# A change to a kernel

A Trainium2 kernel in raw Bass. Each change is traced through the code before it is run; then its result is given, and at the end why.

## The inputs

From the reference program:

~~~python
kernel_name = 'mk_conv_seq_d2_conv_nchw512_r4_d43c47'
~~~

The reference program's inputs, by name, type and shape:

~~~text
x: float32 [2, 128, 56, 56]
L0_conv_w_qs: float32 [128, 128]
L0_conv_b_qs: float32 [128]
L0_conv_w_vs: float32 [128, 128]
L0_conv_b_vs: float32 [128]
L0_conv_mix_w: float32 [2, 16]
L0_conv_w_out: float32 [128, 128]
L0_conv_bn_gamma: float32 [128]
L0_conv_bn_beta: float32 [128]
L1_conv_gamma: float32 [1, 128, 1, 1]
L1_conv_w_qkv: float32 [384, 128]
L1_conv_w_out: float32 [128, 128]
L1_conv_cpb_w0: float32 [32, 2]
L1_conv_cpb_b0: float32 [32]
L1_conv_cpb_w1: float32 [32, 32]
L1_conv_cpb_b1: float32 [32]
L1_conv_cpb_w2: float32 [8, 32]
L1_conv_cpb_b2: float32 [8]
~~~

## The kernel

This version passes the check below. Parts that the changes do not touch are left out, as marked.

~~~python
import numpy as np
import concourse.bass as bass
from concourse import mybir
from contextlib import ExitStack
F32, F16, BF16 = mybir.dt.float32, mybir.dt.float16, mybir.dt.bfloat16
ALU, ACT, AX = mybir.AluOpType, mybir.ActivationFunctionType, mybir.AxisListType
NB, C, H, W = 2, 128, 56, 56
N = H * W
HP = H // 2
NP = HP * HP
QB = 8 * W
ROWS8 = H // 8
QT = 2 * W
TILES = QB // QT
QT0 = 128
HD = 16
D = 2 * H - 1
DR = D + 1
TROWS = 4
# ... lines 20 to 28 left out
QW, KW, VW, OW, BV, BQ, BK, WG = 0, 256, 512, 576, 704, 768, 770, 772
C_ID, C_SEL, C_FLIP, C_ONE, C_QM, C_KM, C_MEAN, C_EPS, CW = 0, 128, 132, 188, 189, 191, 193, 321, 322
S_W0Y, S_W0X, S_W1, S_W2, S_B0, S_B1, S_B2, S_WQ, S_BQ, S_GBN, S_BETA, S_GLN, SW = (
    0, 128, 256, 384, 512, 513, 514, 515, 643, 644, 645, 646, 647)
B_SUM, B_MEAN, B_LOG, B_TOP, B_EXP, B_DEN, B_GBN, BW = 0, 2, 4, 20, 28, 44, 52, 53
A_Q, A_K, AW = 0, 2, 4
NET = [(step - depth, depth) for step in range(ROUNDS + 2) for depth in (2, 1, 0) if 0 <= step - depth < ROUNDS]
# ... lines 36 to 42 stand in the diff
    def __init__(self, i):
        self.i = i
        self.biased = i >= FIRST1
        groups = GROUPS1 if self.biased else GROUPS0
        k = i - FIRST1 if self.biased else i
        self.group = i // ROWS8
        self.b, self.g, self.u = k // (groups * ROWS8), k // ROWS8 % groups, k % ROWS8
        self.tiles = 28 if self.biased else 7
        self.keys = 128 if self.biased else QT
        if self.biased:
            self.work = [(p, t, c) for p in range(2) for t in range(TILES) for c in range(7)]
# ... lines 54 to 58 left out
    def queries(self, t):
        return QT0 // 2 if self.u == ROWS8 - 1 and t == 3 else QT0
UNITS = [Unit(i) for i in range(FIRST1 + NB * GROUPS1 * ROWS8)]
BASE = [0]
for unit in UNITS:
    BASE.append(BASE[-1] + unit.tiles)
STEPS = [(unit, kt) for unit in UNITS for kt in range(unit.tiles)]
# ... lines 66 to 83 stand in the diff
    STAGES.append(stages(unit.i))
def at_stage(stage, s):
    return [i for i, steps in enumerate(STAGES) if steps[stage] == s]
class Plan:
    def __init__(self):
        self.pairs = {(s, w): [] for s in range(-PRE, LAST + POST) for w in "ab"}
# ... lines 90 to 93 left out
    def start(self, i):
        return BASE[i] if i >= 0 else -7
    def window(self, unit):
        first, end = self.start(unit.i - 1) - 1, BASE[unit.i] - 1
        if not unit.biased and 0 < unit.u < ROWS8 - 1:
            return (first, end - 1) if unit.u % 2 else (first - 1, end)
        return first - (not unit.biased and unit.u > 0), end
    def deal_pairs(self):
        for unit in UNITS:
# ... lines 103 to 105 left out
    def place_jobs(self):
# ... lines 107 to 111 left out
        for unit in UNITS:
# ... lines 113 to 116 left out
            if unit.biased:
                put(BASE[i] - 10 if i > FIRST1 else BASE[i] - 1, "a", "s", i, 0)
                put(BASE[i] - 1, "a", "s", i, 1)
            else:
                put(BASE[i] - 1, "b", "s", i, 0)
            put(STAGES[i]["projected"], "b", "o", i)
        for n in range(len(NET)):
            put(n, "b", "n", n)
        put(2, "b", "x", 0)
        put(4, "b", "x", 1)
# ... lines 127 to 133 stand in the diff
                continue
            before = range(BASE[first.i - 4], BASE[first.i - 2] + UNITS[first.i - 2].tiles - 3)
            todo = [("k", group, n, p) for n in range(7) for p in range(2)] + [("v", group, m) for m in range(4)]
            for k, job in enumerate(todo):
                put(before[k * len(before) // len(todo)], "b", *job)
        for b in range(NB):
            first = FIRST1 + b * GROUPS1 * ROWS8
            steps = range(BASE[first - 6], BASE[first - 4])
# ... lines 142 to 161 left out
    def last(self, kind, match):
        return max(self.nth[j] + 1 for j in self.order if j[0] in kind and match(j))
PLAN = Plan()
def bank_of(job):
    return RING0 + PLAN.ring[job] % RING
def build(nc, x, small, mixes, consts, wg0, wg1, out):
    ctx = ExitStack()
    with ctx:
        def sb(name, shape, dt=F32):
            return ctx.enter_context(nc.sbuf_tensor(name, shape, dt))
        def sem(name):
            return ctx.enter_context(nc.semaphore(name))
        src = [sb(f"src{b}", [C, N]) for b in range(NB)]
        xacc = sb("xacc", [C, NB * N])
        cst = sb("cst", [128, CW])
        sml = sb("sml", [128, SW])
        bar = sb("bar", [128, BW])
        pi = sb("pi", [128, 8])
        wg = [sb(f"wg{k}", [128, WG]) for k in range(2)]
        biases = [sb(f"biases{k}", [128, AW]) for k in range(2)]
        quarter = [sb(f"quarter{k}", [128, 3]) for k in range(2)]
        marks = sb("marks", [128, 4])
        keys = [sb(f"keys{k}", [128, 2, 28 * 128], F16) for k in range(2)]
        vals = [sb(f"vals{k}", [128, 28, 4, HD + 1]) for k in range(2)]
        q_stack = sb("q_stack", [128, 4, QB], F16)
        q_two = [sb(f"q_two{k}", [128, 2, QB], F16) for k in range(2)]
        projected = sb("projected", [128, 2, QB])
        high = sb("high", [128, QB], F16)
        eye16 = sb("eye16", [128, 128], F16)
        probs = sb("probs", [128, 3, 4, QB])
        junk = sb("junk", [QT, 4, QB], BF16)
        maxes0 = sb("maxes0", [QT0, 2, 4, 4, 2])
        maxes1 = sb("maxes1", [QT, 2, TILES, 2, 7])
# ... lines 195 to 202 stand in the diff
        bstage = sb("bstage", [128, 4, BROWS * W], F16)
        mstage = sb("mstage", [128, 2, 2, MROWS * W], BF16)
        P = ctx.enter_context(nc.psum_tensor("P", [128, 8, 512], F32))
        early = mstage[:, :, :, :].rearrange("p a s n -> p (a s n)").bitcast(F32)
        pooled = [early[:, 0:NP], early[:, 4100:4100 + NP]]
        mix = early[:, 800:800 + 1024]
        pos = early[:, 1824:1824 + 5 * DR].rearrange("p (a n) -> p a n", n=DR)
        tall = early[:, 2400:2400 + H * HP].rearrange("p (y x) -> p y x", x=HP)
        posq = early[:, 4000:4000 + 4 * ROUNDS]
        narrow = [early[:, 5000 + 256 * k:5256 + 256 * k].rearrange("p (a s j) -> p a s j", a=2, j=32) for k in range(2)]
        flat = bstage[:, :, :].rearrange("p s n -> p (s n)")
        tab_hi, tab_lo = flat[:, 0:ROUNDS * TC], flat[:, ROUNDS * TC:2 * ROUNDS * TC]
        tab_bf = flat[:, 2 * ROUNDS * TC:3 * ROUNDS * TC].bitcast(BF16)
        lots = flat[:, 3 * ROUNDS * TC:3 * ROUNDS * TC + 10 * 448].bitcast(F32).rearrange("p (a n) -> p a n", n=448)
# ... lines 217 to 222 stand in the diff
        t_lo = nc.dram_tensor("t_lo", (8, DR * D), F16)
# ... lines 224 to 231 stand in the diff
        cleared, xacc_made = sem("cleared"), sem("xacc_made")
        pool_steps, pooled_made = [sem("pool_steps0"), sem("pool_steps1")], sem("pooled_made")
        pos_made, pos_steps, logs_made = sem("pos_made"), sem("pos_steps"), sem("logs_made")
        net_mm, net_act, net_dve = sem("net_mm"), sem("net_act"), sem("net_dve")
        table_made, table_stored, spread = sem("table_made"), sem("table_stored"), sem("spread")
        sums_of_x, pi_mm, pi_act, pi_dve, pi_made = (
            sem("sums_of_x"), sem("pi_mm"), sem("pi_act"), sem("pi_dve"), sem("pi_made"))
        proj_made, copied, high_made, stacked = (sem(n) for n in ("proj_made", "copied", "high_made", "stacked"))
        vproj, vals_made = sem("vproj"), sem("vals_made")
        ln_mean, ln_cent, ln_sq, ln_var, ln_own, ln_inv, ln_done = (sem(n) for n in (
            "ln_mean", "ln_cent", "ln_sq", "ln_var", "ln_own", "ln_inv", "ln_done"))
# ... lines 243 to 250 stand in the diff
        mbias_in = [sem("mbias_in0"), sem("mbias_in1")]
        out_stored = sem("out_stored")
        ident = eye16[0:QT, 0:QT]
# ... lines 254 to 259 stand in the diff
            if job[0] == "q":
                unit = UNITS[job[1]]
                return src[unit.b][:, unit.u * QB:(unit.u + 1) * QB], job[2], QB
            first = UNITS[job[1] * ROWS8]
            if first.biased:
                return src[first.b][:, job[2] * QB:(job[2] + 1) * QB], job[3], QB
            return pooled[first.b][:, job[2] * HALF:(job[2] + 1) * HALF], 0, HALF
        def group_of(job):
            return UNITS[job[1]].group if job[0] in "qso" else job[1]
        def is_biased(group):
            return group >= NB * GROUPS0
        def loads(group):
            nth = group // 2 + 1
            return 16 * (5 * min(nth, NB * GROUPS0 // 2) + max(0, nth - NB * GROUPS0 // 2))
        def load_group(eng, group):
            k = group % 2
            if is_biased(group):
                eng.dma_start(wg[k][:, :], wg1[(group - NB * GROUPS0) % GROUPS1]).then_inc(wg_loaded[k], 16)
                return
            packed = wg0[group % GROUPS0]
            eng.dma_start(wg[k][:, :], packed).then_inc(wg_loaded[k], 16)
# ... lines 281 to 286 left out
        def _(sp):
            sp.dma_start(cst[:, :], consts).then_inc(small_loaded, 16)
            sp.dma_start(src[0][:, :], x[0]).then_inc(x_loaded[0], 16)
            sp.dma_start(sml[:, :], small).then_inc(small_loaded, 16)
            sp.wait_ge(blank, 1)
            for s in range(4):
                sp.dma_start(marks[32 * s:32 * s + 24, 0:3], consts[0:24, C_QM:C_KM + 1]).then_inc(marks_loaded, 16)
                sp.dma_start(marks[32 * s + 24:32 * s + 25, 3:4], consts[MAXROW:MAXROW + 1, C_ONE:C_ONE + 1])\
                    .then_inc(marks_loaded, 16)
            sp.dma_start(src[1][:, :], x[1]).then_inc(x_loaded[1], 16)
            sp.dma_start(mix, mixes).then_inc(mix_loaded, 16)
            sp.wait_ge(table_made, 3 * ROUNDS)
            for t, tab in ((t_hi, tab_hi), (t_lo, tab_lo), (t_bf, tab_bf)):
                for j in range(4):
                    dst = bass.AP(tensor=t, offset=j * TC, ap=[[DR * D, 8], [4 * TC, ROUNDS], [1, TC]])
                    rows = tab[32 * j:32 * j + 8, :].rearrange("h (r c) -> h r c", c=TC)
                    sp.dma_start(dst, rows).then_inc(table_stored, 16)
            sp.wait_ge(table_stored, 3 * 4 * 16)
            for h in range(8):
                base = h * DR * D
                for half, t in enumerate((t_hi, t_lo)):
# ... lines 308 to 318 stand in the diff
                rows = g_max[4 * unit.g + 2 * p:4 * unit.g + 2 * p + 2, :, unit.u * QB:unit.u * QB + MROWS * W]
                sp.dma_start(mstage[0:QT, p, :, :], rows.rearrange("s p n -> p s n")).then_inc(mbias_in[p], 16)
            def stage_rows(i, lo, hi, arrived):
                unit = UNITS[i]
                rows = g_bias[4 * unit.g:4 * unit.g + 4, :, unit.u * QB + lo * W:unit.u * QB + hi * W]
                sp.dma_start(bstage[0:QT, :, lo * W:hi * W], rows.rearrange("s p n -> p s n")).then_inc(arrived, 16)
            sp.wait_ge(proj_made, IDLE0)
            sp.wait_ge(vproj, NB * GROUPS0)
            stage_max(FIRST1, 0)
            stage_max(FIRST1, 1)
            stage_rows(FIRST1, SPLIT, BROWS, upper_in)
            stage_rows(FIRST1, 0, SPLIT, lower_in)
            for i in range(FIRST1 - 1, len(UNITS)):
                k = i - FIRST1
                if i >= FIRST1 and k:
                    sp.wait_ge(lower_free, k)
                    stage_rows(i, 0, SPLIT, lower_in)
                if i + 2 < len(UNITS):
                    sp.wait_ge(neg_made[0], FIRST1 + k + 2)
                    stage_max(i + 2, 0)
                if i >= FIRST1 and i + 1 < len(UNITS):
                    sp.wait_ge(upper_free, k + 1)
                    stage_rows(i + 1, SPLIT, BROWS, upper_in)
                if i + 2 < len(UNITS):
                    sp.wait_ge(neg_made[1], k + 2)
                    stage_max(i + 2, 1)
                if i > FIRST1 and UNITS[i - 1].g == GROUPS1 - 1:
                    unit = UNITS[i - 1]
                    sp.wait_ge(added, i)
# ... lines 348 to 350 left out
            sp.wait_ge(added, len(UNITS))
            sp.dma_start(out[unit.b][:, unit.u * QB:(unit.u + 1) * QB],
                         xacc[:, unit.b * N + unit.u * QB:unit.b * N + (unit.u + 1) * QB]).then_inc(out_stored, 16)
            sp.wait_ge(out_stored, NB * ROWS8 * 16)
        @block.gpsimd
        def _(pool):
            G = nc.gpsimd
# ... lines 358 to 360 left out
            G.memset(marks[:, :], 0.0).then_inc(blank, 1)
# ... lines 362 to 366 left out
            G.memset(vals0[0], 1.0)
            G.memset(vals0[1], 1.0).then_inc(cleared, 1)
            def scale_weights(group):
                k = group % 2
                pool.wait_ge(wg_loaded[k], loads(group))
                if is_biased(group):
                    qb, kb, n = wg[k][:, BQ:BQ + 2], wg[k][:, BK:BK + 2], 2
                    one = cst[:, C_ONE:C_ONE + 1]
                    G.tensor_scalar(wg[k][:, KW:KW + 256], wg[k][:, KW:KW + 256], HD ** -0.5, None, ALU.mult)
                else:
                    qb, kb, n = quarter[k][:, 0:1], quarter[k][:, 2:3], 1
                    one = marks[:, 3:4]
                    blocks = wg[k][:, QW:QW + 512].rearrange("c (s j) -> c s j", j=64)
                    G.tensor_scalar(narrow[k][:, 0, :, 0:24], blocks[:, 0:4, 0:24], 1.0, None, ALU.mult)
                    G.tensor_scalar(narrow[k][:, 1, :, 0:24], blocks[:, 4:8, 0:24], HD ** -0.5, None, ALU.mult)
                G.tensor_scalar(biases[k][:, A_Q:A_Q + n], qb, 1.0, None, ALU.mult)
                G.tensor_scalar(biases[k][:, A_K:A_K + n], kb, HD ** -0.5, one, ALU.mult, ALU.add).then_inc(wg_ready, 1)
            def weigh_output(group):
# ... lines 385 to 416 stand in the diff
                k, c = group % 2, "qk".index(job[0])
                mask = cst[:, (C_QM, C_KM)[c] + 1:(C_QM, C_KM)[c] + 2] if is_biased(group) else marks[:, 2 * c:2 * c + 1]
                f, h = projected[:, n % 2, 0:width], high[:, 0:width]
                pool.wait_ge(copied, n + 1)
                if n:
                    pool.wait_ge(stacked, n)
                G.tensor_scalar(h, f, mask, None, ALU.mult).then_inc(high_made, 1)
                if job[0] == "q":
# ... lines 425 to 446 stand in the diff
                own = pool_steps[1]
                pool.wait_ge(x_loaded[b], 16)
                pool.wait_ge(pooled_made, 1)
                G.tensor_tensor(tall, img[:, :, 0::2], img[:, :, 1::2], ALU.add).then_inc(own, 1)
                pool.wait_ge(own, 1)
                G.tensor_tensor(tall[:, :, 1:HP], tall[:, :, 1:HP], img[:, :, 1:W - 2:2], ALU.add).then_inc(own, 1)
                pool.wait_ge(own, 2)
                G.tensor_tensor(px, tall[:, 0::2, :], tall[:, 1::2, :], ALU.add).then_inc(own, 1)
                pool.wait_ge(own, 3)
                G.tensor_tensor(px[:, 1:HP, :], px[:, 1:HP, :], tall[:, 1:H - 2:2, :], ALU.add).then_inc(own, 1)
                pool.wait_ge(own, 4)
                G.tensor_scalar(pooled[b], pooled[b], 1.0 / 9.0, None, ALU.mult).then_inc(own, 1)
                pool.wait_ge(own, 5)
                G.tensor_scalar(px[:, 0, :], px[:, 0, :], 1.5, None, ALU.mult).then_inc(own, 1)
                pool.wait_ge(own, 6)
                G.tensor_scalar(px[:, :, 0], px[:, :, 0], 1.5, None, ALU.mult).then_inc(pooled_made, 1)
            pool.wait_ge(small_loaded, 32)
# ... lines 464 to 494 stand in the diff
            def free(job):
                n = PLAN.ring[job] - RING
                if n < 0:
                    return
                last = PLAN.order[n]
                count = PLAN.nth[last] + 1
                if last[0] == "c":
                    pe.wait_ge(max_done, count)
                elif last[0] in "qk":
                    pe.wait_ge(copied, count)
                elif last[0] == "v":
                    pe.wait_ge(vals_made, count)
                elif last[0] == "s":
                    pe.wait_ge(shifted, count)
                elif last[0] == "o":
                    pe.wait_ge(added, count)
                elif last[0] == "n":
                    pe.wait_ge(net_act, count)
                elif last[0] == "m":
# ... lines 514 to 520 left out
            def stacks_ready(unit, k):
                if k == 0:
                    pe.wait_ge(stacked, 1 + max(PLAN.nth["q", unit.i, int(unit.biased)],
                                                PLAN.last("k", lambda j: j[1] == unit.group) - 1))
                elif not unit.biased and unit.u < ROWS8 - 1 and k == 6:
                    pe.wait_ge(stacked, 1 + PLAN.nth["q", unit.i + 1, 0])
# ... lines 527 to 546 left out
            def scores(s, p, final=True):
# ... lines 548 to 551 left out
                if kt == 0:
                    pe.wait_ge(shifted, 1 + PLAN.nth["s", unit.i, p if unit.biased else 0])
                for r in range(2):
# ... lines 555 to 558 left out
                    else:
                        rows = slice(32 * (2 * p + r), 32 * (2 * p + r) + 25)
                        last = mm(P[0:QT, 2 * p + r, 0:QB], keys0[unit.group % 2][rows, kt * QT:(kt + 1) * QT],
                                  q_two[unit.i % 2][rows, 0, :], start=True, stop=True, skip_group_check=True)
                if not unit.biased and final:
                    last.then_inc(st_made, 1)
            def biases(s, p):
# ... lines 566 to 571 left out
                for r in range(2):
                    for e in range(2):
                        at = (H - 1 - 2 * kt - e) * W
                        last = mm(P[64 * e:64 * e + W, 2 * p + r, 0:QB], flip[:, :],
                                  bstage[0:QT, 2 * p + r, at:at + QB], start=False, stop=True, skip_group_check=True)
                last.then_inc(st_made, 1)
            def values(s):
                unit, kt = STEPS[s]
                pe.wait_ge(exp_done, 2 * s + 2)
                if kt == 0:
                    pe.wait_ge(vals_made, PLAN.last("v", lambda j: j[1] == unit.group))
                    if unit.i:
                        pe.wait_ge(sums_made, unit.i)
                kr = unit.keys
                table = vals[unit.group % 2] if unit.biased else vals0[unit.group % 2]
                for h in range(4):
                    last = mm(P[32 * h:32 * h + HD + 1, PV, 0:QB], table[0:kr, kt, h, :], probs[0:kr, s % 3, h, :],
                              start=kt == 0, stop=kt == unit.tiles - 1, skip_group_check=True)
                    if h == 0 and unit.biased and kt == 16:
                        last.then_inc(upper_free, 1)
                    if h == 0 and unit.biased and kt == unit.tiles - 1:
                        last.then_inc(lower_free, 1)
                last.then_inc(pv_done, 1)
            def project(job):
                tokens, p, width = stack_source(job)
                group = group_of(job)
                first = UNITS[group * ROWS8]
# ... lines 599 to 604 left out
                pe.wait_ge(wg_ready, group + 1)
                if first.biased:
                    pe.wait_ge(ln_done, ROWS8 * (first.b + 1))
                elif job[0] == "k":
                    pe.wait_ge(pooled_made, first.b + 1)
                else:
                    pe.wait_ge(x_loaded[first.b], 16)
# ... lines 612 to 614 left out
            def project_values(job):
                _, group, m = job
                first = UNITS[group * ROWS8]
                if first.biased:
                    pe.wait_ge(ln_done, ROWS8 * (first.b + 1))
                else:
                    pe.wait_ge(pooled_made, first.b + 1)
                free(job)
                tokens = src[first.b] if first.biased else pooled[first.b]
                for slot in range(7):
                    for e in range(2 if first.biased else 1):
                        rows = W if first.biased else QT
                        at = (7 * m + slot) * QT + e * W
                        last = mm(P[64 * e:64 * e + rows, bank_of(job), 64 * slot:64 * slot + 64], tokens[:, at:at + rows],
                                  wg[group % 2][:, VW:VW + 64], start=True, stop=True)
                last.then_inc(vproj, 1)
            def turn_maxima(job):
                _, i, p = job
                unit = UNITS[i]
                pe.wait_ge(neg_made[p], 1 + (i - FIRST1 if p else i))
# ... lines 635 to 637 left out
                mm(P[:, bank, 0:QB], eye16[:, :], q_stack[:, slot, :], start=True, stop=False, skip_group_check=True)
                if unit.biased:
                    for t in range(TILES):
                        last = mm(P[:, bank, t * QT:(t + 1) * QT], negmax1[:, p, t, :], ident, start=False, stop=True,
                                  skip_group_check=True)
                else:
                    if unit.tile0:
                        mm(P[:, bank, 0:QT0 // 2], negmax0[:, (i - 1) % 2, 3, :], eye16[:, QT0 // 2:QT0], start=False,
                           stop=True, skip_group_check=True)
                    for t in range(unit.wide):
                        size, at = unit.queries(t), unit.tile0 + t * QT0
                        width = min(size, QB - at)
                        last = mm(P[:, bank, at:at + width], negmax0[0:size, i % 2, t, :], eye16[0:size, 0:width],
                                  start=False, stop=True, skip_group_check=True)
                last.then_inc(neg_turned, 1)
            def project_out(job):
                _, j = job
                unit = UNITS[j]
                if not unit.biased:
# ... lines 657 to 663 stand in the diff
                r, depth = NET[n]
                o = P[:, bank_of(job), 0:TC]
                if depth:
                    pe.wait_ge(net_dve, NET_HIDDEN.index((r, depth - 1)) + 1)
                    free(job)
                    w = (S_W1, S_W2)[depth - 1]
                    mm(o, sml[:, w:w + 128], lots[:, 2 + depth, 0:TC], start=True, stop=True).then_inc(net_mm, 1)
                else:
# ... lines 672 to 674 left out
                    rows = posq[:, 4 * r:4 * r + 4].unsqueeze(2).broadcast_to([128, TROWS, D])
                    mm(o, sml[:, S_W0Y:S_W0Y + 128], rows, start=True, stop=False)
                    mm(o, sml[0:1, S_W0X:S_W0X + 128], pos[0:1, 4, 0:D].unsqueeze(1).broadcast_to([1, TROWS, D]),
                       start=False, stop=True).then_inc(net_mm, 1)
            def mixture(job):
                bank = bank_of(job)
# ... lines 681 to 685 left out
                else:
# ... lines 687 to 689 left out
                    for k in range(8):
                        last = mm(P[:, bank, 2 * k:2 * k + 2], mix[:, 128 * k:128 * k + 128], bar[:, B_MEAN:B_MEAN + 2],
                                  start=True, stop=True)
                    last.then_inc(pi_mm, 1)
            def moment(job):
                kind, b, n = job
                if kind == "m":
                    pe.wait_ge(added, GROUPS0 * ROWS8 * (b + 1))
# ... lines 698 to 700 left out
                else:
                    pe.wait_ge(ln_sq, ROWS8 * b + n + 1)
                    free(job)
                    mm(P[:, bank_of(job), 0:QB], mean, lnt[:, 0, :], start=True, stop=True).then_inc(ln_var, 1)
# ... lines 705 to 721 left out
            pe.wait_ge(cleared, 1)
# ... lines 723 to 760 left out
        def _(act):
# ... lines 762 to 768 left out
            def exponentials(s, p):
# ... lines 770 to 774 left out
                A(probs[0:kr, s % 3, 2 * p:2 * p + 2, :], P[0:kr, 2 * p:2 * p + 2, 0:QB], ACT.Exp).then_inc(exp_done, 1)
            def take_projection(job):
# ... lines 777 to 782 left out
                A(projected[:, n % 2, 0:width], P[:, bank_of(job), 0:width], ACT.Identity, bias=biases[k][:, at:at + 1])\
                    .then_inc(copied, 1)
            def shift(job):
                _, i, p = job
                act.wait_ge(neg_turned, PLAN.nth[job] + 1)
                A(q_two[i % 2][:, p, :], P[:, bank_of(job), 0:QB], ACT.Copy).then_inc(shifted, 1)
            def network(job):
# ... lines 790 to 797 left out
                A(lots[:, depth, 0:TC], P[:, bank_of(job), 0:TC], ACT.Identity, bias=sml[:, b:b + 1]).then_inc(net_act, 1)
# ... lines 799 to 806 left out
            def moment(job):
# ... lines 808 to 814 left out
                else:
# ... lines 816 to 818 left out
                    A(lnt[:, 1, :], P[:, bank_of(job), 0:QB], ACT.Ln, bias=cst[:, C_EPS:C_EPS + 1]).then_inc(ln_own, 1)
# ... lines 820 to 833 left out
            for s in range(-PRE, LAST + POST):
                for p, w in enumerate("ab"):
                    if 0 <= s < LAST:
                        exponentials(s, p)
                    for j in at_stage("copied", s) if p == 0 else []:
                        act.wait_ge(pv_done, s - 1)
                        if SUMS0 <= j < SLOW:
                            act.wait_ge(scaled_made, j - SUMS0 + 1)
                        elif j >= SLOW + 2:
                            act.wait_ge(scaled_made, j - 1)
                        A(sums_of(j), P[:, PV, 0:QB], ACT.Copy).then_inc(sums_made, 1)
# ... lines 845 to 848 left out
        def _(dve):
            V = nc.vector
            def pool_source(b):
# ... lines 852 to 855 left out
                V.tensor_tensor(tall, img[:, :, 0::2], img[:, :, 1::2], ALU.add).then_inc(own, 1)
                dve.wait_ge(own, 1)
                V.tensor_tensor(tall[:, :, 1:HP], tall[:, :, 1:HP], img[:, :, 1:W - 2:2], ALU.add).then_inc(own, 1)
                dve.wait_ge(own, 2)
                V.tensor_tensor(px, tall[:, 0::2, :], tall[:, 1::2, :], ALU.add).then_inc(own, 1)
                dve.wait_ge(own, 3)
                V.tensor_tensor(px[:, 1:HP, :], px[:, 1:HP, :], tall[:, 1:H - 2:2, :], ALU.add).then_inc(own, 1)
                dve.wait_ge(own, 4)
                V.tensor_scalar(pooled[b], pooled[b], 1.0 / 9.0, None, ALU.mult).then_inc(own, 1)
                dve.wait_ge(own, 5)
                V.tensor_scalar(px[:, 0, :], px[:, 0, :], 1.5, None, ALU.mult).then_inc(own, 1)
                dve.wait_ge(own, 6)
                V.tensor_scalar(px[:, :, 0], px[:, :, 0], 1.5, None, ALU.mult).then_inc(pooled_made, 1)
            def first_pass0(unit, k, what):
                t, c = what
                size, n = unit.queries(t), unit.wide
                for r in range(4):
                    job = ("c", unit.i, k, r)
                    settle(PLAN.ring[job] - RING)
                    dve.wait_ge(scores_made, PLAN.nth[job] + 1)
                    V.tensor_reduce(out=maxes0[0:size, unit.i % 2, t, HALVES[r], c:c + 1],
                                    in_=P[0:size, bank_of(job), 0:HALF], op=ALU.max, axis=AX.X).then_inc(max_done, 1)
                if k + 1 == len(unit.work):
                    dve.wait_ge(max_done, PLAN.nth["c", unit.i, k, 3] + 1)
                    if unit.i:
                        dve.wait_ge(neg_turned, PLAN.nth["s", unit.i - 1, 0] + 1)
                    V.tensor_reduce(out=negmax0[:, unit.i % 2, 0:n, 24::32], in_=maxes0[:, unit.i % 2, 0:n, :, :],
                                    op=ALU.max, axis=AX.X, negate=True).then_inc(neg_made[0], 1)
            def first_pass1(unit, k, what):
                p, t, c = what
                if (t, c) == (0, 0):
                    dve.wait_ge(mbias_in[p], 16 * (unit.i - FIRST1 + 1))
                for r in range(2):
                    job = ("c", unit.i, k, r)
                    settle(PLAN.ring[job] - RING)
                    dve.wait_ge(scores_made, PLAN.nth[job] + 1)
# ... lines 892 to 896 left out
                if k + 1 in (len(unit.work) // 2, len(unit.work)):
                    dve.wait_ge(max_done, PLAN.nth["c", unit.i, k, 1] + 1)
                    if unit.i > FIRST1:
                        dve.wait_ge(neg_turned, PLAN.nth["s", unit.i - 1, p] + 1)
                    V.tensor_reduce(out=negmax1[:, p, :, 48::64], in_=maxes1[:, p, :, :, :], op=ALU.max, axis=AX.X,
                                    negate=True).then_inc(neg_made[p], 1)
            waiting = []
            def settle(n):
                while waiting and PLAN.ring[waiting[0]] <= n:
# ... lines 906 to 908 left out
                    elif job[0] == "n":
                        network(job)
                    else:
                        mixture_end()
            def place_values(job):
                _, group, m = job
# ... lines 915 to 921 stand in the diff
                    table = vals[k] if biased else vals0[k]
                    last = V.tensor_tensor(
                        table[rows, 7 * m:7 * m + 7, :, 0:HD],
                        P[rows, bank_of(job), 0:448].rearrange("k (a s d) -> k a s d", s=4, d=HD),
                        wg[k][rows, BV:BV + 64].rearrange("k (s d) -> k s d", d=HD).unsqueeze(1)
                        .broadcast_to([size, 7, 4, HD]), ALU.add)
                last.then_inc(vals_made, 1)
            def add_up(job):
                _, j = job
                unit = UNITS[j]
                dve.wait_ge(yproj, j + 1)
# ... lines 933 to 935 left out
                acc, y = xacc[:, at:at + QB], P[:, bank_of(job), 0:QB]
                if unit.biased:
                    V.tensor_tensor(acc, y, acc, ALU.add).then_inc(added, 1)
                else:
                    V.scalar_tensor_tensor(out=acc, in0=y, scalar=bar[:, B_GBN:B_GBN + 1], in1=acc,
                                           op0=ALU.mult, op1=ALU.add).then_inc(added, 1)
            def network(job):
# ... lines 943 to 945 left out
                if depth < 2:
                    if r:
                        dve.wait_ge(net_mm, NET.index((r - 1, depth + 1)) + 1)
                    V.scalar_tensor_tensor(out=lots[:, 3 + depth, 0:TC], in0=lots[:, depth, 0:TC], scalar=0.1,
                                           in1=lots[:, depth, 0:TC], op0=ALU.mult, op1=ALU.max).then_inc(net_dve, 1)
                    return
                cols = slice(r * TC, (r + 1) * TC)
                V.tensor_copy(tab_hi[:, cols], lots[:, 2, 0:TC]).then_inc(table_made, 1)
                V.tensor_copy(tab_bf[:, cols], lots[:, 2, 0:TC]).then_inc(table_made, 1)
                dve.wait_ge(table_made, 3 * r + 1)
                V.tensor_tensor(tab_lo[:, cols], lots[:, 2, 0:TC], tab_hi[:, cols], ALU.subtract).then_inc(table_made, 1)
            own, partner = slice(B_LOG, B_LOG + 8), slice(B_LOG + 8, B_LOG + 16)
            def mixture_begin(job):
                dve.wait_ge(pi_mm, 2)
                V.tensor_copy(bar[:, B_LOG:B_LOG + 16], P[:, bank_of(job), 0:16]).then_inc(pi_dve, 1)
                dve.wait_ge(pi_dve, 1)
                V.tensor_tensor(bar[:, B_TOP:B_TOP + 8], bar[:, own], bar[:, partner], ALU.max).then_inc(pi_dve, 1)
                dve.wait_ge(pi_dve, 2)
                V.tensor_tensor(bar[:, own], bar[:, own], bar[:, B_TOP:B_TOP + 8], ALU.subtract).then_inc(pi_dve, 1)
                V.tensor_tensor(bar[:, partner], bar[:, partner], bar[:, B_TOP:B_TOP + 8], ALU.subtract).then_inc(pi_dve, 1)
            def mixture_end():
# ... lines 967 to 970 left out
                V.reciprocal(bar[:, B_TOP:B_TOP + 8], bar[:, B_DEN:B_DEN + 8]).then_inc(pi_dve, 1)
                dve.wait_ge(pi_dve, 6)
                V.tensor_tensor(pi[:, :], bar[:, B_EXP:B_EXP + 8], bar[:, B_TOP:B_TOP + 8], ALU.mult).then_inc(pi_made, 1)
            def centre(job):
                _, b, n = job
                dve.wait_ge(ln_mean, ROWS8 * b + n + 1)
                V.tensor_tensor(src[b][:, n * QB:(n + 1) * QB], xacc[:, b * N + n * QB:b * N + (n + 1) * QB],
                                P[:, bank_of(job), 0:QB], ALU.subtract).then_inc(ln_cent, 1)
            def normed(job):
                _, b, n = job
                cols = slice(n * QB, (n + 1) * QB)
                dve.wait_ge(ln_inv, ROWS8 * b + n + 1)
                V.scalar_tensor_tensor(out=src[b][:, cols], in0=src[b][:, cols], scalar=sml[:, S_GLN:S_GLN + 1],
                                       in1=lnt[:, 1, :], op0=ALU.mult, op1=ALU.mult).then_inc(ln_done, 1)
# ... lines 985 to 1007 left out
            V.scalar_tensor_tensor(out=pos[:, 1, :], in0=pos[:, 0, :], scalar=-1.0, in1=pos[:, 0, :],
                                   op0=ALU.mult, op1=ALU.max).then_inc(pos_steps, 1)
            V.tensor_scalar(pos[:, 3, :], pos[:, 0, :], 1.0, -1.0, ALU.min, ALU.max).then_inc(pos_steps, 1)
            for s in range(-PRE, LAST + POST):
                for w in "ab":
                    for group in PLAN.pairs[s, w]:
                        (first_pass1 if group[0].biased else first_pass0)(*group)
                    settle(len(PLAN.order))
                    beside(s, w)
                if s == 0:
                    for b in range(NB):
                        dve.wait_ge(x_loaded[b], 16)
                        V.tensor_reduce(out=bar[:, B_SUM + b:B_SUM + b + 1], in_=src[b][:, :], op=ALU.add, axis=AX.X)\
                            .then_inc(sums_of_x, 1)
                if s == -2:
                    dve.wait_ge(logs_made, 1)
                    dve.wait_ge(pos_steps, 2)
                    V.tensor_tensor(pos[:, 4, :], pos[:, 2, :], pos[:, 3, :], ALU.mult).then_inc(pos_steps, 1)
                    dve.wait_ge(pos_steps, 3)
                    for j in range(4):
                        q = slice(32 * j, 32 * j + 32)
                        last = V.tensor_copy(posq[q, :].rearrange("p (r a) -> p r a", a=TROWS),
# ... lines 1030 to 1039 stand in the diff
    import concourse.bacc as _bacc
    from concourse import mybir as _mybir
    from concourse.bass_utils import run_bass_kernel_spmd as _run
    a = {k: _np.asarray(v) for k, v in inputs.items()}
    f = _np.float32
    def pack(wq, bq, wk, bk, wv, bv, wo, groups, heads_of, width, part_of):
        blocks = 48 // width if width == 16 else 4
        w = _np.zeros((groups, 128, WG), f)
        for g in range(groups):
            for s in range(4):
                h, part, p, r = heads_of(g, s), part_of(s), s // 2, s % 2
                rows = slice(h * 16 + part * width, h * 16 + part * width + width)
# ... lines 1052 to 1094 left out
    for half in range(2):
# ... lines 1096 to 1114 left out
~~~

## The check

Each version is built for the chip and then run in the instruction-level simulator with its race detector on. The run must end, and the outputs must be finite and agree with the reference within bounds. A version can fail by a data race, a semaphore race, a deadlock, NaN or inf, wrong values, a read of memory that it has not written, or a refusal by the build. The simulator fills memory that was never written with NaN and refuses most reads of bytes that still belong to an earlier tile.

## Change 1, to the kernel above

~~~diff
--- before.py
+++ after.py
@@ -36,7 +36,8 @@
 NET_HIDDEN = [layer for layer in NET if layer[1] < 2]
 RING, RING0, PV = 3, 4, 7
 PRE, POST = 14, 14
-SLOW, SUMS0 = 38, 8
+SLOW, SUMS0, RDEN = 42, 6, 4
+CLEARS = 7
 GROUPS0, GROUPS1 = 4, 2
 FIRST1 = NB * GROUPS0 * ROWS8
 class Unit:
@@ -66,18 +67,18 @@
 LAST = len(STEPS)
 HALVES = (2, 3, 0, 1)
 def stages(i):
-    gap = min(6, max(2, SLOW - i)) if i < FIRST1 else 2
+    gap = min(7, max(2, SLOW - i)) if i < FIRST1 else 2
     before = STAGES[-1] if STAGES else {}
     at = {"copied": BASE[i + 1] + 1}
-    def follow(stage, step, other):
-        at[stage] = max(step, before.get(other, step))
-    follow("stored", at["copied"], "loaded")
-    follow("loaded", at["stored"] + gap, "inverted")
-    follow("inverted", at["loaded"] + gap, "stored_back")
-    follow("stored_back", at["inverted"] + 1, "widened")
-    follow("widened", at["stored_back"] + gap, "projected")
-    at["multiplied"] = at["widened"] + gap
-    at["projected"] = at["multiplied"] + 1
+    def follow(stage, step):
+        at[stage] = max(step, before.get(stage, step))
+    follow("stored", at["copied"])
+    follow("loaded", at["stored"] + gap)
+    follow("inverted", at["loaded"] + gap)
+    follow("stored_back", at["inverted"] + 1)
+    follow("widened", max(at["stored_back"] + gap, before.get("projected", 0) - 4 * (gap > 2)))
+    follow("multiplied", at["widened"] + gap)
+    follow("projected", at["multiplied"] + 2)
     return at
 STAGES = []
 for unit in UNITS:
@@ -127,7 +128,7 @@
         for group in range(1, len(UNITS) // ROWS8):
             first = UNITS[group * ROWS8]
             if not first.biased:
-                at = BASE[first.i - 3] + 6
+                at = BASE[first.i - 3]
                 put(at, "b", "k", group, 0, 0)
                 put(at + 2, "b", "k", group, 1, 0)
                 put(at + 4, "b", "v", group, 0)
@@ -195,8 +196,9 @@
         negmax0 = sb("negmax0", [QT0, 2, 4, 128], F16)
         negmax1 = sb("negmax1", [QT, 2, TILES, 128], F16)
         sums = [sb(f"sums{k}", [128, QB]) for k in range(2)]
-        den = sb("den", [QT, 4, TILES])
-        rden = sb("rden", [QT, 4, TILES])
+        den = sb("den", [QT, 2, 4, TILES])
+        rden = sb("rden", [QT, 2, 4, TILES])
+        wout = [sb(f"wout{k}", [128, 128]) for k in range(2)]
         rwide = sb("rwide", [128, QB])
         flip = sb("flip", [QT, W], F16)
         lnt = sb("lnt", [128, 2, QB])
@@ -217,6 +219,10 @@
         early_sums = keys[0][:, :, :].rearrange("p a n -> p (a n)").bitcast(F32).rearrange("p (k n) -> p k n", n=QB)
         def sums_of(j):
             return early_sums[:, j % SUMS0, :] if j < SLOW else sums[j % 2][:, :]
+        def rwide_of(j):
+            return early_sums[:, SUMS0 + j % 2, :] if j < SLOW else rwide[:, :]
+        def rwide_free(j):
+            return j - 1 if j < SLOW else 0 if j == SLOW else j
         keys0 = [keys[1][:, 0, k * NP:(k + 1) * NP] for k in range(2)]
         vals0 = [vals[1][:, 7 * k:7 * k + 7, :, :] for k in range(2)]
         t_hi = nc.dram_tensor("t_hi", (8, DR * D), F16)
@@ -224,8 +230,8 @@
         t_bf = nc.dram_tensor("t_bf", (8, DR * D), BF16)
         g_bias = nc.dram_tensor("g_bias", (8, QT, D * W), F16)
         g_max = nc.dram_tensor("g_max", (8, QT, (D - 1) * W), BF16)
-        d_den = nc.dram_tensor("d_den", (4, QB), F32)
-        d_rden = nc.dram_tensor("d_rden", (4, QB), F32)
+        d_den = nc.dram_tensor("d_den", (RDEN, 4, QB), F32)
+        d_rden = nc.dram_tensor("d_rden", (RDEN, 4, QB), F32)
         small_loaded, mix_loaded, x_loaded = sem("small_loaded"), sem("mix_loaded"), [sem("x_loaded0"), sem("x_loaded1")]
         wg_loaded, wg_ready, wout_ready = [sem("wg_loaded0"), sem("wg_loaded1")], sem("wg_ready"), sem("wout_ready")
         blank, marks_loaded = sem("blank"), sem("marks_loaded")
@@ -243,8 +249,9 @@
         scores_made, max_done, neg_made = sem("scores_made"), sem("max_done"), [sem("neg_made0"), sem("neg_made1")]
         neg_turned, shifted = sem("neg_turned"), sem("shifted")
         st_made, exp_done, pv_done = sem("st_made"), sem("exp_done"), sem("pv_done")
-        sums_made, den_out, den_in, rden_made, rden_out, rden_in = (sem(n) for n in (
-            "sums_made", "den_out", "den_in", "rden_made", "rden_out", "rden_in"))
+        sums_made, rden_made = sem("sums_made"), sem("rden_made")
+        den_out, den_in, rden_out, rden_in = ([sem(f"{n}{k}") for k in range(2)] for n in (
+            "den_out", "den_in", "rden_out", "rden_in"))
         scaled_made, yproj, added = sem("scaled_made"), sem("yproj"), sem("added")
         upper_in, upper_free, lower_in, lower_free = (
             sem("upper_in"), sem("upper_free"), sem("lower_in"), sem("lower_free"))
@@ -254,6 +261,10 @@
         q_flat = q_stack[:, :, :].rearrange("k a n -> k (a n)")
         mean = cst[:, C_MEAN:C_MEAN + 128]
         IDLE0 = PLAN.last("qk", lambda j: j[1] < (FIRST1 if j[0] == "q" else NB * GROUPS0))
+        def landed(j):
+            return 16 * (j // 2 + 1)
+        def clears(k):
+            return 1 + (k + 1) * (2 * CLEARS + 2)
         def key_columns(group, p, n, rows):
             return keys[group % 2][rows, p, n * 512:(n + 1) * 512].rearrange("k (a c) -> k a c", c=64)[:, :, 0:W]
         def stack_source(job):
@@ -308,11 +319,13 @@
                     rows = bass.AP(tensor=t, offset=base, ap=[[1, W], [D, D], [1, W]])
                     dst = bass.AP(tensor=g_bias, offset=(h * QT + half * W) * D * W, ap=[[D * W, W], [W, D], [1, W]])
                     sp.dma_start(dst, rows).then_inc(spread, 16)
+                    sp.wait_ge(spread, (4 * h + half + 1) * 16)
                 for a in range(2):
                     rows = bass.AP(tensor=t_bf, offset=base + a * D, ap=[[1, W], [D, D - 1], [1, W]])
                     dst = bass.AP(tensor=g_max, offset=(h * QT + a * W) * (D - 1) * W,
                                   ap=[[(D - 1) * W, W], [W, D - 1], [1, W]])
                     sp.dma_start(dst, rows).then_inc(spread, 16)
+                    sp.wait_ge(spread, (4 * h + a + 3) * 16)
             sp.wait_ge(spread, 8 * 4 * 16)
             def stage_max(i, p):
                 unit = UNITS[i]
@@ -385,32 +398,36 @@
                 first = UNITS[group * ROWS8]
                 k, at = group % 2, 2 * first.g + first.b
                 pool.wait_ge(pi_made, 1)
-                G.tensor_scalar(wg[k][:, OW:OW + 128], wg[k][:, OW:OW + 128], pi[:, at:at + 1], None, ALU.mult)\
+                if group >= 2:
+                    pool.wait_ge(yproj, (group - 1) * ROWS8)
+                G.tensor_scalar(wout[k][:, :], wg[k][:, OW:OW + 128], pi[:, at:at + 1], None, ALU.mult)\
                     .then_inc(wout_ready, 1)
             def normalise(s):
                 for j in at_stage("multiplied", s):
-                    pool.wait_ge(rden_in, 16 * (j + 1))
-                    G.tensor_tensor(rwide[:, :], sums_of(j), rwide[:, :], ALU.mult).then_inc(scaled_made, 1)
+                    pool.wait_ge(rden_in[j % 2], landed(j))
+                    G.tensor_tensor(rwide_of(j), sums_of(j), rwide_of(j), ALU.mult).then_inc(scaled_made, 1)
                 for j in at_stage("widened", s):
-                    pool.wait_ge(rden_out, 16 * (j + 1))
-                    if j:
-                        pool.wait_ge(yproj, j)
-                    pool.dma_start(rwide[:, :], d_rden[:, :].unsqueeze(1).broadcast_to([4, 32, QB])).then_inc(rden_in, 16)
+                    pool.wait_ge(rden_out[j % 2], landed(j))
+                    if rwide_free(j) > 0:
+                        pool.wait_ge(yproj, rwide_free(j))
+                    pool.dma_start(rwide_of(j), d_rden[j % RDEN].unsqueeze(1).broadcast_to([4, 32, QB])).then_inc(rden_in[j % 2], 16)
                 for j in at_stage("stored_back", s):
                     pool.wait_ge(rden_made, j + 1)
-                    if j:
-                        pool.wait_ge(rden_in, 16 * j)
-                    pool.dma_start(d_rden[:, :].rearrange("s (p a) -> p s a", a=TILES), rden[:, :, :]).then_inc(rden_out, 16)
+                    if j >= RDEN:
+                        pool.wait_ge(rden_in[j % 2], landed(j - RDEN))
+                    pool.dma_start(d_rden[j % RDEN].rearrange("s (p a) -> p s a", a=TILES), rden[:, j % 2, :, :])\
+                        .then_inc(rden_out[j % 2], 16)
                 for j in at_stage("loaded", s):
-                    pool.wait_ge(den_out, 16 * (j + 1))
-                    if j:
-                        pool.wait_ge(rden_made, j)
-                    pool.dma_start(den[:, :, :], d_den[:, :].rearrange("s (p a) -> p s a", a=TILES)).then_inc(den_in, 16)
+                    pool.wait_ge(den_out[j % 2], landed(j))
+                    if j >= 2:
+                        pool.wait_ge(rden_made, j - 1)
+                    pool.dma_start(den[:, j % 2, :, :], d_den[j % RDEN].rearrange("s (p a) -> p s a", a=TILES))\
+                        .then_inc(den_in[j % 2], 16)
                 for j in at_stage("stored", s):
                     pool.wait_ge(sums_made, j + 1)
-                    if j:
-                        pool.wait_ge(den_in, 16 * j)
-                    pool.dma_start(d_den[:, :], sums_of(j)[HD:128:32, :]).then_inc(den_out, 16)
+                    if j >= RDEN:
+                        pool.wait_ge(den_in[j % 2], landed(j - RDEN))
+                    pool.dma_start(d_den[j % RDEN], sums_of(j)[HD:128:32, :]).then_inc(den_out[j % 2], 16)
             def stack(job):
                 _, p, width = stack_source(job)
                 group, n = group_of(job), PLAN.nth[job]
@@ -425,22 +442,25 @@
                     unit = UNITS[job[1]]
                     o = q_stack[:, 2 * (unit.i % 2) + p if unit.biased else unit.slot, :]
                 elif is_biased(group):
-                    pool.wait_ge(cleared, 3 if k == 0 else 5)
+                    pool.wait_ge(cleared, clears(k))
                     o = key_columns(group, p, job[2], slice(0, 128))
                     f, h = (a.rearrange("k (a c) -> k a c", c=W) for a in (f, h))
                 else:
                     o = keys0[k][:, job[2] * HALF:(job[2] + 1) * HALF]
                 pool.wait_ge(high_made, n + 1)
                 G.tensor_tensor(o, f, h, ALU.add).then_inc(stacked, 1)
-            def clear_second(k):
-                if k == 0:
-                    pool.wait_ge(scaled_made, SLOW)
-                G.memset(keys[k][:, :, :], 0.0)
-                G.memset(vals[k][:, :, :, :], 0.0).then_inc(cleared, 1)
-                pool.wait_ge(cleared, 2 + 2 * k)
-                G.memset(vals[k][0:W, :, :, HD:HD + 1], 1.0)
+            def clear_second(k, c):
+                if c < CLEARS:
+                    if k == 0 and c == 0:
+                        pool.wait_ge(yproj, SLOW)
+                    part, slots = 28 * 128 // CLEARS, 28 // CLEARS
+                    G.memset(keys[k][:, :, c * part:(c + 1) * part], 0.0).then_inc(cleared, 1)
+                    G.memset(vals[k][:, c * slots:(c + 1) * slots, :, :], 0.0).then_inc(cleared, 1)
+                    return
+                pool.wait_ge(cleared, clears(k) - 2)
+                G.memset(vals[k][0:W, :, :, HD:HD + 1], 1.0).then_inc(cleared, 1)
                 G.memset(vals[k][64:64 + W, :, :, HD:HD + 1], 1.0).then_inc(cleared, 1)
-                pool.wait_ge(cleared, 3 + 2 * k)
+                pool.wait_ge(cleared, clears(k))
             def pool_source(b):
                 img = src[b][:, :].rearrange("c (y x) -> c y x", x=W)
                 px = pooled[b].rearrange("c (y x) -> c y x", x=HP)
@@ -464,31 +484,37 @@
             pool.wait_ge(marks_loaded, 8 * 16)
             scale_weights(0)
             for s in range(-PRE, LAST + POST):
-                normalise(s)
                 for w in "ab":
                     for job in PLAN.jobs[s - 1, w] if s > -PRE else []:
                         if job[0] in "qk":
                             stack(job)
+                normalise(s)
                 if s == -1:
                     scale_weights(1)
-                if s == STAGES[SLOW - 1]["multiplied"] + 3:
-                    clear_second(0)
+                for k, at in ((0, STAGES[SLOW - 1]["projected"] + 1), (1, BASE[FIRST1 + 1] + 9)):
+                    if at <= s <= at + CLEARS:
+                        clear_second(k, s - at)
                 if s == 10:
                     weigh_output(0)
                     weigh_output(1)
                 if s == BASE[8]:
                     pool_source(1)
-                if s == BASE[FIRST1 + 1] + 9:
-                    clear_second(1)
                 for group in range(2, len(UNITS) // ROWS8):
-                    done = STAGES[(group - 1) * ROWS8 - 1]["projected"]
-                    if s == done + 1:
-                        pool.wait_ge(yproj, (group - 1) * ROWS8)
+                    early_load = group < NB * GROUPS0
+                    at = BASE[(group - 1) * ROWS8] + 4 if early_load else STAGES[(group - 1) * ROWS8 - 1]["projected"] + 1
+                    if s == at:
+                        if early_load:
+                            pool.wait_ge(copied, PLAN.last("qk", lambda j: group_of(j) == group - 2))
+                            pool.wait_ge(vals_made, PLAN.last("v", lambda j: j[1] == group - 2))
+                            pool.wait_ge(wg_ready, group - 1)
+                            pool.wait_ge(wout_ready, group - 1)
+                        else:
+                            pool.wait_ge(yproj, (group - 1) * ROWS8)
                         load_group(pool, group)
-                    if s == done + 5:
+                    if s == at + 7:
                         scale_weights(group)
-                        if not is_biased(group):
-                            weigh_output(group)
+                    if early_load and s == BASE[group * ROWS8] + 10:
+                        weigh_output(group)
         @block.tensor
         def _(pe):
             mm = nc.tensor.matmul
@@ -657,7 +683,8 @@
                     pe.wait_ge(wout_ready, unit.group + 1)
                 pe.wait_ge(scaled_made, j + 1)
                 free(job)
-                mm(P[:, bank_of(job), 0:QB], wg[unit.group % 2][:, OW:OW + 128], rwide[:, :], start=True, stop=True)\
+                mm(P[:, bank_of(job), 0:QB], wg[unit.group % 2][:, OW:OW + 128] if unit.biased else wout[unit.group % 2][:, :],
+                   rwide_of(j), start=True, stop=True)\
                     .then_inc(yproj, 1)
             def network(job):
                 n = job[1]
@@ -915,7 +942,7 @@
                 biased, k = UNITS[group * ROWS8].biased, group % 2
                 dve.wait_ge(vproj, PLAN.nth[job] + 1)
                 if biased:
-                    dve.wait_ge(cleared, 3 if k == 0 else 5)
+                    dve.wait_ge(cleared, clears(k))
                 for e in range(2 if biased else 1):
                     size = W if biased else QT
                     rows = slice(64 * e, 64 * e + size)
@@ -1030,10 +1057,10 @@
                                              pos[q, 4, :].rearrange("p (r b a) -> p r b a", b=4, a=TROWS)[:, :, j, :])
                     last.then_inc(pos_steps, 1)
                 for j in at_stage("inverted", s):
-                    dve.wait_ge(den_in, 16 * (j + 1))
-                    if j:
-                        dve.wait_ge(rden_out, 16 * j)
-                    V.reciprocal(rden[:, :, :], den[:, :, :]).then_inc(rden_made, 1)
+                    dve.wait_ge(den_in[j % 2], landed(j))
+                    if j >= 2:
+                        dve.wait_ge(rden_out[j % 2], landed(j - 2))
+                    V.reciprocal(rden[:, j % 2, :, :], den[:, j % 2, :, :]).then_inc(rden_made, 1)
             settle(len(PLAN.order))
 def kernel(**inputs):
     import numpy as _np
~~~

### Trace

**Step 1. Hunks in order.**
- `SLOW` 38→42, `SUMS0` 8→6, new `RDEN` and `CLEARS`.
- `stages`: gap limit 7, stages monotone per stage, `projected` two steps after `multiplied`.
- `place_jobs`: early `k`/`v` jobs move six steps earlier.
- SBUF: `den` and `rden` doubled, `wout` added.
- `rwide_of` and `rwide_free`: `rwide` lives in `keys[0]` while `j < SLOW`.
- DRAM `d_den`/`d_rden` get four slots. Four DMA semaphores are split by parity, with `landed` and `clears` as counts.
- SP waits after each spread DMA.
- Pool: `weigh_output`, `normalise`, `clear_second`, stack order and weight loads.
- PE lhsT becomes `wout`. DVE waits in `place_values` and the reciprocal change.

**Step 2. Aliasing in `keys[0]`.** It holds 2·28·128 fp16 = 14336 B, which is eight fp32 rows of 448. Sums take slots 0–5 and `rwide_of` takes 6 and 7, so nothing overlaps. Sums reuse: ACT waits `scaled_made, j - SUMS0 + 1`. For j=6 that is 1, so unit 0 has been multiplied out of slot 0. For j=44 the wait is 43, so unit 42 has left `sums[0]`. The store DMA's read of sums lies earlier on the same chain: pool waits `den_out` before loading, long before it multiplies.

**Step 3. `rwide` reuse.** `rwide_free(j) = j - 1` below 42: j=2 waits `yproj` 1, so unit 0's matmul has read slot 6. j=42 moves to the separate `rwide` and needs no wait. j=43 waits `yproj` 43, which is unit 42. Those counts are right.

**Step 4. Can these waits deadlock?** `BASE[i] = 7i` to 56.
- For i ≤ 35, gap 7: stored 7i+8, loaded 7i+15, inverted 7i+22, stored back 7i+23, widened 7i+30, multiplied 7i+37, projected 7i+39. Widened needs unit i−2 projected, at 7i+25, which is earlier.
- i=36: widened 280, multiplied 286, projected 288.
- i=37: widened 284, multiplied 289, projected 291. It needs unit 35, projected at 284.
- i=38 (gap 4): stored back 283, widened max(287, 291−4) = 287. It needs unit 36, projected at 288, one step later.

Does PE reach 288b without pool work after 287? That matmul needs `scaled_made` 37, issued by pool at 286. In 286–288 PE runs unit 41's kt 0–1 and opens unit 42's first pass (window from 286). Unit 42's first stacks must be in place for 286, and pool performs `stack` for `jobs[s - 1]` before `normalise(s)`, so those precede the blocked widen. The next stack needed, unit 43's query at `k == 6`, belongs late in the window 286–293. The exact placement of `q` jobs is left out, but no printed line needs one here. DVE at 287 inverts unit 39, whose load was issued at 284. No cycle appears.
- i=39: widened 291, needs unit 37 at 291. i=40: 296, needs unit 38 at 293. i=41: 302, projected 306. i=42: widened 309, multiplied 311, projected 313. i=43: widened 316, after 313.
- Last unit, 83: copied LAST+1, loaded +3, inverted +5, widened +8, multiplied +10, projected +12, inside `POST` = 14.

**Step 5. Semaphore counts by parity.** `landed(j) = 16 * (j // 2 + 1)`: j=0 and 1 give 16, j=2 gives 32. The skill's DMA page warns that two transfers in flight on one semaphore let an early partial count satisfy a wait. Do j and j+2 overlap?
- `den_out`: load j−2 waits its landing at 7j+1, before store j at 7j+8.
- `den_in`: load j waits `rden_made, j - 1`, which follows DVE's wait on `den_in` for j−2.
- `rden_out`: reciprocal j waits `landed(j - 2)` before store-back j can be released.
- `rden_in`: multiply 36 at 286 precedes widen 38 at 287; multiply 37 at 289 precedes widen 39 at 291.

Each semaphore has one transfer outstanding.

**Step 6. DRAM and `den`/`rden` slots.** Store 4 waits `den_in[0]` ≥ 16, so slot 0 was read. Store-back 4 waits `rden_in[0]` ≥ 16. Load 2 waits `rden_made` 1, freeing `den` slot 0. Reciprocal 2 waits `rden_out[0]` ≥ 16, freeing `rden` slot 0. All four are covered.

**Step 7. Weights.** Group 2 loads at 53 after the last q/k `copied` and `vals_made` of group 0, `wg_ready` 1 and `wout_ready` 1: every reader of `wg[0]`, `narrow[0]`, `biases[0]` and `quarter[0]` is covered. `scale_weights` runs at 60, the first k job at 77. `weigh_output(2)` at 108 waits `yproj` 7, so PE has finished `wout[0]`. Group 7 loads at 298 and needs `wout_ready` 6, supplied at 255. Group 8 loads at 356 after `yproj` 49; its scaling at 363 precedes its jobs at 364. `wout` is all 128 partitions and columns, written before `wout_ready` allows PE to read.

**Step 8. Clearing.** `clear_second(0)` runs 307–314 after `yproj` 42, so sums and `rwide` slots in `keys[0]` are dead. Seven parts of 512 columns and four slots cover 3584 and 28. Counts: 1+14 = 15 = `clears(0) - 2`, then 17. Second: 17+14 = 31, then 33. The k=1 clear starts at 429; pool already waited `sums_made` 56 at 393, which follows every PE read of `keys0` and `vals0`. Stack and `place_values` wait the full counts.

**Step 9. Space, spread and earlier jobs.** Growth is 1024 B for `wout` plus 128 B. `BROWS` and `MROWS` are not printed; 63 and 62 are the rows the accesses imply. Large fixed buffers then sum:
- `src`, `xacc` 50176; `cst` to `pi` 4120; `wg` and small ones 6248; `keys`, `vals` 43904: 104448.
- Query buffers, `projected`, `high`, `eye16` 11904; `probs`, `junk` 25088; maxima 4800: 146240.
- `sums` 3584, `den`/`rden` 256, `wout` 1024, `rwide`, `flip`, `lnt` 5488: 156592. Stages 28224+27776: 212592.

The skill's SBUF page leaves about 208 KiB, 212992 B. Padding every tensor to 32 B adds 176, giving 212768. It fits narrowly, subject to the unseen constants.

Spread counts 4h+half+1 and 4h+a+3 follow issue order, ending at 32·16. Group 2's k at 77 writes `keys0[0]` after group 0's scores, ordered by PE order, `copied`, then stack.

**Step 10. Forecast.** The riskiest access is the widening DMA into `keys[0]` slots 6–7, most tightly unit 38 at 287. `pool.wait_ge(yproj, rwide_free(j))` closes the reuse, and the PE path to 288 needs nothing later from pool. Residual doubts are the narrow space margin and unseen job placement. The forecast is a pass.

Verdict before the run: it passes the check (chance of passing: 80 in 100).

### Result

The version passed the check. It also gave the right result on a Trainium2 chip.

## Why change 1 passed

A near version failed with a semaphore race:

~~~text
SemaphoreRace: Pool (I-1310) waits for semaphore $155 rden_out >= 576, which can be met by Pool (I-1287) (incremented it to 576) and also by Pool (I-1293) (incremented it to 592): on hardware the wait may pass after either.
~~~

From that version to this one:

~~~diff
--- before.py
+++ after.py
@@ -250,6 +250,7 @@
         neg_turned, shifted = sem("neg_turned"), sem("shifted")
         st_made, exp_done, pv_done = sem("st_made"), sem("exp_done"), sem("pv_done")
-        sums_made, den_out, den_in, rden_made, rden_out, rden_in = (sem(n) for n in (
-            "sums_made", "den_out", "den_in", "rden_made", "rden_out", "rden_in"))
+        sums_made, rden_made = sem("sums_made"), sem("rden_made")
+        den_out, den_in, rden_out, rden_in = ([sem(f"{n}{k}") for k in range(2)] for n in (
+            "den_out", "den_in", "rden_out", "rden_in"))
         scaled_made, yproj, added = sem("scaled_made"), sem("yproj"), sem("added")
         upper_in, upper_free, lower_in, lower_free = (
@@ -261,4 +262,6 @@
         mean = cst[:, C_MEAN:C_MEAN + 128]
         IDLE0 = PLAN.last("qk", lambda j: j[1] < (FIRST1 if j[0] == "q" else NB * GROUPS0))
+        def landed(j):
+            return 16 * (j // 2 + 1)
         def clears(k):
             return 1 + (k + 1) * (2 * CLEARS + 2)
@@ -402,28 +405,28 @@
             def normalise(s):
                 for j in at_stage("multiplied", s):
-                    pool.wait_ge(rden_in, 16 * (j + 1))
+                    pool.wait_ge(rden_in[j % 2], landed(j))
                     G.tensor_tensor(rwide_of(j), sums_of(j), rwide_of(j), ALU.mult).then_inc(scaled_made, 1)
                 for j in at_stage("widened", s):
-                    pool.wait_ge(rden_out, 16 * (j + 1))
+                    pool.wait_ge(rden_out[j % 2], landed(j))
                     if rwide_free(j) > 0:
                         pool.wait_ge(yproj, rwide_free(j))
-                    pool.dma_start(rwide_of(j), d_rden[j % RDEN].unsqueeze(1).broadcast_to([4, 32, QB])).then_inc(rden_in, 16)
+                    pool.dma_start(rwide_of(j), d_rden[j % RDEN].unsqueeze(1).broadcast_to([4, 32, QB])).then_inc(rden_in[j % 2], 16)
                 for j in at_stage("stored_back", s):
                     pool.wait_ge(rden_made, j + 1)
                     if j >= RDEN:
-                        pool.wait_ge(rden_in, 16 * (j - RDEN + 1))
+                        pool.wait_ge(rden_in[j % 2], landed(j - RDEN))
                     pool.dma_start(d_rden[j % RDEN].rearrange("s (p a) -> p s a", a=TILES), rden[:, j % 2, :, :])\
-                        .then_inc(rden_out, 16)
+                        .then_inc(rden_out[j % 2], 16)
                 for j in at_stage("loaded", s):
-                    pool.wait_ge(den_out, 16 * (j + 1))
+                    pool.wait_ge(den_out[j % 2], landed(j))
                     if j >= 2:
                         pool.wait_ge(rden_made, j - 1)
                     pool.dma_start(den[:, j % 2, :, :], d_den[j % RDEN].rearrange("s (p a) -> p s a", a=TILES))\
-                        .then_inc(den_in, 16)
+                        .then_inc(den_in[j % 2], 16)
                 for j in at_stage("stored", s):
                     pool.wait_ge(sums_made, j + 1)
                     if j >= RDEN:
-                        pool.wait_ge(den_in, 16 * (j - RDEN + 1))
-                    pool.dma_start(d_den[j % RDEN], sums_of(j)[HD:128:32, :]).then_inc(den_out, 16)
+                        pool.wait_ge(den_in[j % 2], landed(j - RDEN))
+                    pool.dma_start(d_den[j % RDEN], sums_of(j)[HD:128:32, :]).then_inc(den_out[j % 2], 16)
             def stack(job):
                 _, p, width = stack_source(job)
@@ -1055,7 +1058,7 @@
                     last.then_inc(pos_steps, 1)
                 for j in at_stage("inverted", s):
-                    dve.wait_ge(den_in, 16 * (j + 1))
+                    dve.wait_ge(den_in[j % 2], landed(j))
                     if j >= 2:
-                        dve.wait_ge(rden_out, 16 * (j - 1))
+                        dve.wait_ge(rden_out[j % 2], landed(j - 2))
                     V.reciprocal(rden[:, j % 2, :, :], den[:, j % 2, :, :]).then_inc(rden_made, 1)
             settle(len(PLAN.order))
~~~

The easiest place to break is the `rden_out` count in `normalise`. Up to unit 34 the schedule widens unit j in the step that stores back unit j+1, and the `widened` loop comes first. At unit 36 the gap falls from 7 to 6. Its store-back falls at step 273, while unit 35 is widened at 275.

In the near version both stores raise one semaphore, and unit 35's widening waits for `16 * (j + 1)` = 576. The message names that wait and the increments to 576 and 592; those are the store-backs of units 35 and 36, since each store-back adds 16 to `rden_out` in unit order.

The rule behind the message is that an increment which a wait does not count must be ordered after that wait or after the increments that the wait counts. The skill's DMA page gives the hardware reason: each transfer's +16 comes from up to 16 engines finishing independently, so a later transfer can fill an earlier one's count.

Here `.then_inc(rden_out[j % 2], 16)` sends unit 36 to the other semaphore, and unit 35 waits for `landed(35)` = 288 on its own. The next store on that semaphore is unit 37's, at 278. More generally, `dve.wait_ge(rden_out[j % 2], landed(j - 2))` precedes the reciprocal that store-back j needs, so each parity has one store outstanding. The same split covers `den_out`, `den_in` and `rden_in`.

The trace in hindsight. Step 5 decided it: it tested j against j+2 on every parity semaphore and closed `rden_out` with the reciprocal's wait. Step 10 ranked the `keys[0]` widening as riskiest, whereas the near version broke on the `rden_out` count; step 5 had already covered that.

Recounted: unit 38 is widened at 287 and unit 36 projected at 288; the clear counts are 17 and 33; the space sum is 212592 B.

Step 4's PE path rested partly on left-out job placement, and step 9 on the unprinted `BROWS` and `MROWS`. The passing run settles that the build found room and that the simulated run did not hang. The chip run gave the right result as well.

To carry over. When a change to a software pipeline lets the next DMA be issued before the previous one's wait on a shared semaphore, work out the issue steps where the gap shrinks, and check that each increment which a wait does not count is ordered after that wait or after the increments that the wait counts; keeping only one transfer outstanding on each semaphore is one way to get this.
